# A change to a kernel

A Trainium2 kernel in raw Bass. Each change is traced through the code before it is run; then its result is given, and at the end why.

## The inputs

The reference program's inputs, by name, type and shape:

~~~text
x: float32 [2, 512, 144]
cond_1152: float32 [2, 144]
L0_cond_W_qkv: float32 [144, 432]
L0_cond_b_qkv: float32 [432]
L0_cond_W_proj: float32 [144, 144]
L0_cond_b_proj: float32 [144]
L0_cond_W_fc1: float32 [144, 576]
L0_cond_b_fc1: float32 [576]
L0_cond_W_fc2: float32 [576, 144]
L0_cond_b_fc2: float32 [144]
L0_cond_W_ada: float32 [144, 864]
L0_cond_b_ada: float32 [864]
L1_cond_Wq: float32 [144, 144]
L1_cond_Wk: float32 [144, 144]
L1_cond_Wv: float32 [144, 144]
L1_cond_Wp: float32 [144, 144]
L1_cond_bp: float32 [144]
L1_cond_W1: float32 [144, 576]
L1_cond_b1: float32 [576]
L1_cond_W2: float32 [576, 144]
L1_cond_b2: float32 [144]
L1_cond_Wa: float32 [144, 864]
L1_cond_ba: float32 [864]
~~~

## The kernel

This version passes the check below. Parts that the changes do not touch are left out, as marked.

~~~python
import concourse.bass as bass
import concourse.mybir as mybir
from contextlib import ExitStack
F32 = mybir.dt.float32
F32R = mybir.dt.float32r
BF16 = mybir.dt.bfloat16
U32 = mybir.dt.uint32
ALU = mybir.AluOpType
ACT = mybir.ActivationFunctionType
AX = mybir.AxisListType
P = 128
B, T, C = 2, 512, 144
L = 2
H = 16
D = C // H
FF = 4 * C
NT = T // P
R = C - P
NG = 4
HG = H // NG
# ... lines 21 to 28 left out
SCALE = float(D) ** -0.5
# ... lines 30 to 32 left out
Q_RUNS = [(0, 1, 3), (1, 1, 2), (2, 1, 1)]
K_RUNS = [(0, 3, 1), (0, 2, 1), (0, 1, 1)]
PRODUCTS = 6
MROW = PRODUCTS * D
# ... lines 37 to 49 stand in the diff
        if c >= 1 and c - 1 < NF:
            items.append(("tanh", l, b, c - 1))
# ... lines 52 to 62 stand in the diff
    return (qt + 1) * P if l else T
def first_query(l, kt):
    return kt * P if l else 0
def steps():
# ... lines 67 to 93 stand in the diff
            add("side", "DVE", item, 1500, *([("DVE", (*last, i)) for i in range(2)] if l or k else []))
            add("side", "POOL", item, 960, ("DVE", item))
        elif kind == "norm":
            after = [("POOL", ("stats", *item[1:]))]
            if norm:
                after += [("PE", ("hT", *norm[1:], r)) for r in range(2)]
            norm = item
            add("side", "DVE", item, 1060, *after)
        elif kind == "hT":
            k, r = rest[1:]
            add("side", "PE", item, 250 if r else 850, ("DVE", ("norm", l, b, k)))
# ... lines 105 to 123 stand in the diff
        elif kind == "tanh" and l == 0:
            add("side", "ACT", item, 520, ("DVE", ("fc1", *item[1:])))
        elif kind == "gate":
            add("side", "DVE", item, 620, ("ACT", ("fc1" if l else "tanh", *item[1:])))
    for g in range(GROUPS):
# ... lines 129 to 135 stand in the diff
        add("shift", "PE", ("mT", g), 250, ("POOL", ("msplit", g)))
        add("shift", "ACT", ("mT", g), 480, ("PE", ("mT", g)))
        add("rows", "POOL", ("mT", g), 1000, ("ACT", ("mT", g)))
        for u in range(HG * NT):
            kt = u // HG
            w = T - first_query(l, kt)
            n = g * NT + kt
            add("attend", "PE", ("scores", g, u), w / 2.4 + 60 * l, ("rows", ("mT", g)))
            add("attend", "ACT", ("scores", g, u), w / 1.2 + 60, ("PE", ("scores", g, u)),
                *([("PE", ("pv", (n - 2) // NT, (n - 2) % NT))] if n >= 2 else []))
            if u % HG == HG - 1:
                add("gather", "PE", ("pv", g, kt), w * 1.7 + 140, ("ACT", ("scores", g, u)),
                    *([("ACT", ("oT", g - 1))] if g and kt == 0 else []))
        add("gather", "ACT", ("oT", g), 480, ("PE", ("pv", g, NT - 1)), *([("PE", ("o", g - 1))] if g else []))
        add("gather", "PE", ("o", g), 450, ("ACT", ("oT", g)))
# ... lines 151 to 162 stand in the diff
    at = {q: 0 for q in queues}
    free = {engine: 0 for engine in PREFER}
    done, order = {}, {engine: [] for engine in PREFER}
    bank, before, holder = {}, {}, [(None, None)] * BANKS
    while any(at[q] < len(items) for q, items in queues.items()):
        best = None
        for engine, streams in PREFER.items():
            for rank, stream in enumerate(streams):
                q = (engine, stream)
# ... lines 172 to 181 stand in the diff
                    holds = [s == stream and i is not None and (t is None or t > start)
                             for (i, s), t in zip(holder, left)]
                    group = stream if stream in HOLD else "other"
                    others = [s not in HOLD and i is not None and (t is None or t > start)
                              for (i, s), t in zip(holder, left)]
                    calm = at["PE", "max"] == 0 or at["PE", "attend"] == len(queues["PE", "attend"])
                    used = sum(others) if group == "other" else sum(holds)
                    if used >= HOLD.get(group, 5 if calm else 2):
                        mine = [t for h, t in zip(others if group == "other" else holds, left) if h and t is not None]
# ... lines 191 to 202 left out
        start, _, engine, stream, item, k = best
        at[engine, stream] += 1
        free[engine] = done[engine, item] = start + cost[engine, item]
# ... lines 206 to 212 left out
ORDER, BANK, BEFORE = plan()
def ordinals(kinds):
    return {item: n for n, item in enumerate((item for item in SIDE if item[0] in kinds), 1)}
def two_block_kernel(nc, a, out):
    ctx = ExitStack()
    def sb(name, shape, dt=F32):
        return ctx.enter_context(nc.sbuf_tensor(name, shape, dt))
    def ps(name, shape):
        return ctx.enter_context(nc.psum_tensor(name, shape, F32))
    def sem(name):
        return ctx.enter_context(nc.semaphore(name))
    with ctx:
        ident = sb("ident", [P, P])
# ... lines 226 to 228 left out
        onesb = sb("onesb", [P, T], BF16)
        zerosb = sb("zerosb", [P, T], BF16)
        w_qk = [[sb(f"w_qk{l}{i}", [P, QK], F32R) for i in range(2)] for l in range(L)]
        w_v = [sb(f"w_v{l}", [P, C]) for l in range(L)]
        w_qkv_s = [sb(f"w_qkv_s{l}", [SR, 3 * C], F32R) for l in range(L)]
        w_fc1 = [[sb(f"w_fc1{l}{i}", [P, FF], F32R) for i in range(2)] for l in range(L)]
        w_fc1_s = [sb(f"w_fc1_s{l}", [SR, FF], F32R) for l in range(L)]
        w_proj = [sb(f"w_proj{l}", [P, C]) for l in range(L)]
        w_proj_r = [sb(f"w_proj_r{l}", [R + 1, C]) for l in range(L)]
        w_fc2 = [sb(f"w_fc2{l}", [P, NF, C]) for l in range(L)]
        g_proj = [[sb(f"g_proj{l}{b}", [P, C]) for b in range(B)] for l in range(L)]
        g_proj_r = [[sb(f"g_proj_r{l}{b}", [SR, C]) for b in range(B)] for l in range(L)]
# ... lines 241 to 248 stand in the diff
        stat = sb("stat", [P, NT, 6])
        mean = sb("mean", [P, NT, 2])
        veps = sb("veps", [P, NT])
        rstd = sb("rstd", [P, NT])
        half = sb("half", [P, NT])
        hn = sb("hn", [P, NT, C])
        hT = sb("hT", [P, T])
        hT_p = [sb(f"hT_p{i}", [P, T], F32R) for i in range(2)]
        hT_r = sb("hT_r", [R, T])
        hT_s = sb("hT_s", [SR, T], F32R)
        parts = sb("parts", [P, 3, 3, T], BF16)
        rest = sb("rest", [P, T])
        QS = [sb(f"QS{b}", [P, H, T], BF16) for b in range(B)]
        KS = [sb(f"KS{b}", [P, H, T], BF16) for b in range(B)]
# ... lines 263 to 272 left out
        aT = sb("aT", [P, T])
# ... lines 274 to 278 left out
        w_ada = [flat_xh[:, l * 6 * C:(l + 1) * 6 * C] for l in range(L)]
        w_ada_r = [flat_U[0:R + 1, l * 6 * C:(l + 1) * 6 * C] for l in range(L)]
# ... lines 281 to 283 left out
        raw_r = [[(aT[0:R + 1, 0:3 * C], OT[0:R + 1, 0:3 * C])[l],
                  g_fc2[1][l][0:R + 1, :, :].rearrange("p c n -> p (c n)")[:, 0:FF]] for l in range(L)]
        PB = [ps(f"PB{k}", [P, T]) for k in range(BANKS)]
        OB = ps("OB", [P, T])
        def bank_of(item):
# ... lines 289 to 295 stand in the diff
        fc1_in = [sem(f"fc1_in{l}") for l in range(L)]
        rows_zero = sem("rows_zero")
        filled_first = sem("filled_first")
        filled = sem("filled")
        q_zeroed = [sem(f"q_zeroed{b}") for b in range(B)]
        k_zeroed = [sem(f"k_zeroed{b}") for b in range(B)]
        filled_late = sem("filled_late")
        consts = sem("consts")
        pool_step = sem("pool_step")
        dve_step = sem("dve_step")
        th_ready = sem("th_ready")
# ... lines 307 to 313 stand in the diff
        outputs_filled = sem("outputs_filled")
        stats_ready = sem("stats_ready")
        rstd_ready = sem("rstd_ready")
        normed = sem("normed")
        bank_full = [sem(f"bank_full{k}") for k in range(BANKS)]
        bank_free = [sem(f"bank_free{k}") for k in range(BANKS)]
        high_ready = sem("high_ready")
# ... lines 321 to 327 stand in the diff
        o_ready = sem("o_ready")
        u_ready = sem("u_ready")
        t_ready = sem("t_ready")
# ... lines 331 to 333 left out
        for k in range(BANKS):
            for n, i in enumerate((i for i in ORDER["PE"] if BANK.get(i) == k), 1):
# ... lines 336 to 338 left out
        QKN = ordinals(("qk",))
        GATE = ordinals(("gate",))
        HTN = ordinals(("hT",))
        GELU_U = {i: n for n, i in enumerate((i for i in SIDE if i[0] == "fc1" and i[1] == 0), 1)}
        NSTACK = len(Q_RUNS) + len(K_RUNS)
        def full(eng, item):
            eng.wait_ge(bank_full[BANK[item]], nth[item])
        def released(eng, item):
            eng.wait_ge(bank_free[BANK[item]], nth[item])
        def attended(eng, g, kt):
            eng.wait_ge(pv_done, g * NT + kt + 1)
# ... lines 350 to 376 left out
        def _(sp):
            sp.dma_start(cond[:, 0, :], a["cond_1152"][0:P]).then_inc(cond_in, 16)
            sp.dma_start(cond_r[0:R, 0, :], a["cond_1152"][P:C]).then_inc(cond_in, 16)
# ... lines 380 to 395 stand in the diff
            sp.dma_start(raw_r[0][0][R:R + 1], row(a["L0_cond_b_qkv"])).then_inc(qkv_in[0], 16)
            sp.dma_start(w_v[0][:, :], w[0:P, QK:3 * C]).then_inc(qkv_in[0], 16)
            load_ada(0, 1)
            load_x(1)
            sp.wait_ge(filled, 1)
# ... lines 401 to 403 left out
            def load_fc1(l):
                w1, b1 = (a[n] for n in names[l][2:4])
                sp.dma_start(raw[l][1], w1[0:P, :]).then_inc(fc1_in[l], 16)
                sp.dma_start(raw_r[l][1][0:R], w1[P:C, :]).then_inc(fc1_in[l], 16)
                sp.dma_start(raw_r[l][1][R:R + 1], row(b1)).then_inc(fc1_in[l], 16)
            def load_out(l):
                wp, bp, _, _, w2, b2 = (a[n] for n in names[l])
                sp.dma_start(w_proj[l][:, :], wp[0:P, :]).then_inc(proj_in[l], 16)
                sp.dma_start(w_proj_r[l][0:R], wp[P:C, :]).then_inc(proj_in[l], 16)
                sp.dma_start(w_proj_r[l][R:R + 1], row(bp)).then_inc(proj_in[l], 16)
                sp.dma_start(w_fc2[l][:, 0:4, :], w2[0:4 * P, :].rearrange("(c p) n -> p c n", p=P)).then_inc(proj_in[l], 16)
                sp.dma_start(w_fc2[l][0:FW[4], 4, :], w2[4 * P:FF, :]).then_inc(proj_in[l], 16)
                sp.dma_start(w_fc2[l][FW[4]:FW[4] + 1, 4, :], row(b2)).then_inc(proj_in[l], 16)
            def load_rest(part):
                if part == 0:
                    load_fc1(0)
                    for i, name in enumerate(("L1_cond_Wq", "L1_cond_Wk")):
                        sp.dma_start(raw[1][0][:, i * C:(i + 1) * C], a[name][0:P, :]).then_inc(qkv_in[1], 16)
# ... lines 422 to 432 stand in the diff
                kind, *args = item
# ... lines 434 to 478 stand in the diff
            chain = [0]
            def link(ins):
# ... lines 481 to 487 stand in the diff
            link(nc.gpsimd.memset(mask_kq[:, :], 0.0))
            nc.gpsimd.affine_select(out=ident[:, :], in_=ident[:, :], compare_op=ALU.not_equal, fill=1.0,
                                    base=0, pattern=[[-1, P]], channel_multiplier=1)
            nc.gpsimd.affine_select(out=identb[:, :], in_=identb[:, :], compare_op=ALU.not_equal, fill=1.0,
                                    base=0, pattern=[[-1, P]], channel_multiplier=1)
            nc.gpsimd.memset(half[:, :], -0.5).then_inc(consts, 1)
            nc.gpsimd.affine_select(out=mask_qk[:, :], in_=mask_qk[:, :], compare_op=ALU.is_ge, fill=NEG,
                                    base=0, pattern=[[-1, P]], channel_multiplier=1)
            nc.gpsimd.affine_select(out=mask_kq[:, :], in_=mask_kq[:, :], compare_op=ALU.is_ge, fill=NEG,
                                    base=0, pattern=[[1, P]], channel_multiplier=-1).then_inc(consts, 1)
            nc.gpsimd.memset(raw_r[1][0], 0.0)
            nc.gpsimd.memset(w_qkv_s[1][:, :].bitcast(F32), 0.0)
            for l in range(L):
# ... lines 501 to 506 stand in the diff
                pool.wait_ge(gw_filled, 1)
                g = gates[l][b]
                nc.gpsimd.tensor_tensor(g_proj[l][b][:, :], w_proj[l][:, :], g[:, 0, :], ALU.mult)
                nc.gpsimd.tensor_tensor(g_proj_r[l][b][0:R + 1, :], w_proj_r[l][:, :], g[0:R + 1, 0, :], ALU.mult)
# ... lines 511 to 514 left out
            for item in ORDER["POOL"]:
                kind, *args = item
                if kind == "stats":
                    l, b, k = args
                    pool.wait_ge(stats_ready, STATS[item])
                    if STATS[item] == 1:
# ... lines 521 to 528 stand in the diff
                        link(ins)
                        for i in range(L):
                            for j in range(B):
# ... lines 532 to 535 left out
                elif kind == "wsplit":
                    l, k = args
                    pool.wait_ge(high_w, 2 * l + k + 1)
                    low_values(nc.gpsimd, l, k, link).then_inc(low_w[2 * l + k], 1)
                    pool.wait_ge(low_w[2 * l + k], 1)
# ... lines 541 to 553 left out
                elif kind == "mT":
                    g, = args
                    l, b, h = lb(g)
                    released(pool, item)
# ... lines 558 to 572 stand in the diff
                    l, k = args
                    act.wait_ge(fc1_in[l] if k else qkv_in[l], 48 if k else (96 if l else 64))
                    act.wait_ge(filled if l or k else filled_first, 1)
                    for whole, high, low in pieces(l, k):
                        nc.scalar.activation(high, whole, ACT.Copy)
                    r, s = raw_r[l][k], (w_qkv_s, w_fc1_s)[k][l]
                    if k:
                        ins = nc.scalar.activation(s[32:32 + R + 1, :], r, ACT.Copy)
# ... lines 581 to 585 left out
                elif kind == "hT":
# ... lines 587 to 589 left out
                    m = (mod_r if r else mod)[l]
                    dst, n = (hT_r, R) if r else (hT, P)
                    nc.scalar.activation(dst[:, :], bank_of(item)[0:n, :], ACT.Identity, scale=m[:, k, SC, b:b + 1],
                                         bias=m[:, k, SH, b:b + 1]).then_inc(bank_free[BANK[item]], 1)
                elif kind == "qk":
                    l, b, c = args
                    full(act, item)
                    if QKN[item] > 3:
# ... lines 598 to 605 stand in the diff
                    if g >= 2:
                        act.wait_ge(m_in[g % 2], 16 * (g // 2))
                    nc.scalar.activation(mT[:, g % 2, :], bank_of(item).bitcast(BF16)[0:3 * HG, 0:T],
                                         ACT.Copy).then_inc(bank_free[BANK[item]], 1)
                elif kind == "scores":
                    g, u = args
                    kt, j = divmod(u, HG)
                    full(act, item)
# ... lines 614 to 616 left out
                    nc.scalar.activation(probs[:, kt % 2, j, q0:T], bank_of(item)[:, q0:T],
                                         ACT.Exp, scale=SCALE).then_inc(bank_free[BANK[item]], 1)
                elif kind == "oT":
# ... lines 620 to 623 left out
                    if g == 0:
                        act.wait_ge(low_w[2], 1)
                    nc.scalar.activation(OT[:, :], OB[:, :], ACT.Copy).then_inc(o_ready, 1)
                elif kind == "aT":
                    l, b, r = args
                    full(act, item)
                    if (l, b, r) == (0, 0, 1):
                        act.wait_ge(outputs_filled, 1)
                    dst, n = (aT_r[0:R, :], R) if r else (aT[:, :], P)
                    nc.scalar.activation(dst, bank_of(item)[0:n, :], ACT.Copy).then_inc(bank_free[BANK[item]], 1)
                elif kind == "fc1":
                    l, b, c = args
                    full(act, item)
# ... lines 637 to 642 stand in the diff
                                         scale=0.5).then_inc(bank_free[BANK[item]], 1)
                elif kind == "tanh":
# ... lines 645 to 649 left out
        def _(dve):
# ... lines 651 to 658 left out
            nc.vector.tensor_scalar(cond[:, 1, :], cond[:, 0, :], 0.5, None, ALU.mult)
            nc.vector.tensor_scalar(cond_r[0:R, 1, :], cond_r[0:R, 0, :], 0.5, None, ALU.mult).then_inc(silu_ready, 1)
# ... lines 661 to 663 left out
            dve.wait_ge(th_ready, 1)
            dve.wait_ge(silu_ready, 1)
# ... lines 666 to 671 stand in the diff
            nc.vector.memset(aT_r[:, :], 1.0).then_inc(outputs_filled, 1)
            last_norm = None
            for item in ORDER["DVE"]:
                kind, *args = item
                bank = bank_of(item) if item in BANK else None
# ... lines 677 to 699 stand in the diff
                    nc.vector.tensor_copy(gates[l][b][:, :, :], bank[:, 0:2 * C].rearrange("p (k c) -> p k c", k=2)
                                          ).then_inc(bank_free[BANK[item]], 1)
                elif kind == "stats":
# ... lines 703 to 715 left out
                elif kind == "norm":
                    l, b, k = args
                    dve.wait_ge(rstd_ready, STATS[("stats", l, b, k)])
                    dve.wait_ge(stats_ready, STATS[("stats", l, b, k)])
# ... lines 720 to 727 left out
                elif kind == "hT":
                    l, b, k, r = args
                    released(dve, item)
                    if r:
                        nc.vector.tensor_copy(hT_s[64:64 + R, :], hT_r[:, :])
                        link(nc.vector.tensor_copy(hT_s[0:R, :], hT_r[:, :]))
                        nc.vector.tensor_tensor(hT_s[32:32 + R, :], hT_r[:, :], hT_s[0:R, :].bitcast(F32),
                                                ALU.subtract).then_inc(split, 1)
                    else:
                        link(nc.vector.tensor_copy(hT_p[0][:, :], hT[:, :]))
                        nc.vector.tensor_tensor(hT_p[1][:, :], hT[:, :], hT_p[0][:, :].bitcast(F32),
                                                ALU.subtract).then_inc(split, 1)
                elif kind == "qk":
                    l, b, c = args
                    w = QKW[c]
                    dve.wait_ge(high_ready, QKN[item])
                    if QKN[item] > 1:
                        dve.wait_ge(parts_ready, QKN[item] - 1)
                    hi, mid, lo = (parts[0:w, c, i, :] for i in range(3))
                    nc.vector.tensor_tensor(rest[0:w, :], bank[0:w, :], hi, ALU.subtract).then_inc(bank_free[BANK[item]], 1)
                    released(dve, item)
                    link(nc.vector.tensor_copy(mid, rest[0:w, :]))
                    nc.vector.tensor_tensor(lo, rest[0:w, :], mid, ALU.subtract).then_inc(parts_ready, 1)
                elif kind == "v":
# ... lines 752 to 755 left out
                    nc.vector.tensor_copy(V[b][:, 2 * i:2 * i + 2, :, 0:D],
                                          bank[:, 0:2 * C].rearrange("p (t h d) -> p t h d", t=2, h=H)
                                          ).then_inc(bank_free[BANK[item]], 1)
                elif kind == "max":
# ... lines 760 to 764 left out
                    nc.vector.tensor_reduce(negm[:, g % 2, qt, j:j + 1], bank[:, 0:keys_of(g // (B * NG), qt)],
                                            AX.X, ALU.max, negate=True).then_inc(bank_free[BANK[item]], 1)
                elif kind == "o":
# ... lines 768 to 770 left out
                    if l == 0 and g % NG == 0:
                        for i in ((1,) if b else (0, 2)):
                            dve.wait_ge(low_w[i], 1)
# ... lines 774 to 777 left out
                    nc.vector.tensor_tensor(at[b][:, :, h * D:(h + HG) * D].rearrange("p t (j d) -> p t j d", j=HG),
                                            o[:, :, :, 0:D], rden[:, :, :, None].to_broadcast([P, NT, HG, D]),
                                            ALU.mult).then_inc(bank_free[BANK[item]], 1)
                elif kind in ("proj", "fc2"):
# ... lines 782 to 785 left out
                    ins.then_inc(bank_free[BANK[item]], 1)
# ... lines 787 to 802 left out
        def _(pe):
            pe.wait_ge(consts, 2)
            def wide_product(bank, w, w_s, c0, n):
                cols = slice(c0, c0 + n)
                nc.tensor.matmul(bank[0:n, :], w[0][:, cols], hT_p[0][:, :], start=True, stop=False)
                nc.tensor.matmul(bank[0:n, :], w[0][:, cols], hT_p[1][:, :], start=False, stop=False)
                nc.tensor.matmul(bank[0:n, :], w[1][:, cols], hT_p[0][:, :], start=False, stop=False)
                return nc.tensor.matmul(bank[0:n, :], w_s[:, cols], hT_s[:, :], start=False, stop=True)
            for item in ORDER["PE"]:
                kind, *args = item
                if item in BEFORE:
# ... lines 814 to 844 stand in the diff
                    pe.wait_ge(normed, NORM[("norm", l, b, k)])
                    for t in range(NT):
                        src = hn[:, t, P:C] if r else hn[:, t, 0:P]
                        n = R if r else P
                        ins = nc.tensor.transpose(bank[0:n, t * P:(t + 1) * P], src, ident[:, :])
# ... lines 850 to 856 stand in the diff
                    l, b, i = args
                    for t in range(2):
                        tok = slice((2 * i + t) * P, (2 * i + t + 1) * P)
                        o = bank[:, t * C:(t + 1) * C]
                        nc.tensor.matmul(o, hT[:, tok], w_v[l][:, :], start=True, stop=False)
                        ins = nc.tensor.matmul(o, hT_s[:, tok], w_qkv_s[l][:, QK:3 * C], start=False, stop=True)
                    ins.then_inc(filled_bank, 1)
                elif kind == "max":
# ... lines 865 to 877 stand in the diff
                    ins = nc.tensor.matmul(o[:, 0:w], q, KS[b][0:KROWS, h + j, 0:w], start=True, stop=(l == 0))
                    if l:
                        ins = nc.tensor.matmul(o[:, w - P:w], identb[:, :], mask_qk[:, :], start=False, stop=True)
                    ins.then_inc(filled_bank, 1)
                elif kind == "mT":
                    g, = args
                    pe.wait_ge(msplit_ready, g + 1)
                    for t in range(NT):
                        ins = nc.tensor.transpose(bank.bitcast(BF16)[0:3 * HG, t * P:(t + 1) * P],
                                                  msp[:, t, :, :].rearrange("p s j -> p (s j)"), identb[:, :])
                    ins.then_inc(filled_bank, 1)
                elif kind == "scores":
# ... lines 890 to 899 left out
                    ins.then_inc(filled_bank, 1)
# ... lines 901 to 916 left out
                elif kind == "o":
# ... lines 918 to 921 left out
                    ins.then_inc(filled_bank, 1)
                elif kind == "aT":
                    l, b, r = args
                    released(pe, ("o", (l * B + b + 1) * NG - 1))
                    for t in range(NT):
                        src = at[b][:, t, P:C] if r else at[b][:, t, 0:P]
                        n = R if r else P
                        ins = nc.tensor.transpose(bank[0:n, t * P:(t + 1) * P], src, ident[:, :])
                    ins.then_inc(filled_bank, 1)
                elif kind == "proj":
                    l, b, i = args
                    pe.wait_ge(gated, l * B + b + 1)
                    for r in range(2):
                        released(pe, ("aT", l, b, r))
                    for t in range(2):
                        tok = slice((2 * i + t) * P, (2 * i + t + 1) * P)
                        o = bank[:, t * C:(t + 1) * C]
                        nc.tensor.matmul(o, aT[:, tok], g_proj[l][b][:, :], start=True, stop=False)
                        ins = nc.tensor.matmul(o, aT_r[:, tok], g_proj_r[l][b][:, :], start=False, stop=True)
# ... lines 941 to 947 stand in the diff
                    l, b, i = args
                    pe.wait_ge(g_ready, GATE[("gate", l, b, NF - 1)])
                    pe.wait_ge(filled_late, 1)
                    for t in range(2):
                        tok = slice((2 * i + t) * P, (2 * i + t + 1) * P)
                        for c in range(NF):
                            w = SR if c == NF - 1 else P
                            ins = nc.tensor.matmul(bank[:, t * C:(t + 1) * C], U[0:w, c, tok], g_fc2[l][b][0:w, c, :],
                                                   start=(c == 0), stop=(c == NF - 1))
                    ins.then_inc(filled_bank, 1)
# ... lines 958 to 971 left out
~~~

## The check

Each version is built for the chip and then run in the instruction-level simulator with its race detector on. The run must end, and the outputs must be finite and agree with the reference within bounds. A version can fail by a data race, a semaphore race, a deadlock, NaN or inf, wrong values, a read of memory that it has not written, or a refusal by the build. The simulator fills memory that was never written with NaN and refuses most reads of bytes that still belong to an earlier tile.

## Change 1, to the kernel above

~~~diff
--- before.py
+++ after.py
@@ -37,13 +37,11 @@
 KROWS = 96
 SH, SC, GA = 0, 1, 2
 def head_items(l, b):
-    return ([("stats", l, b, 0), ("norm", l, b, 0), ("hT", l, b, 0, 0), ("hT", l, b, 0, 1)]
-            + [("qk", l, b, c) for c in range(3)] + [("v", l, b, i) for i in range(2)])
-def ada_items(l, k):
-    return [("arow", l, k), ("acol", l, k)]
+    return ([("stats", l, b, 0), ("norm", l, b, 0), ("hT", l, b, 0, 1), ("hT", l, b, 0, 0)]
+            + [("qk", l, b, c) for c in (2, 0, 1)] + [("v", l, b, i) for i in range(2)])
 def tail_items(l, b):
     items = [("aT", l, b, 0), ("aT", l, b, 1), ("proj", l, b, 0), ("proj", l, b, 1),
-             ("stats", l, b, 1), ("norm", l, b, 1), ("hT", l, b, 1, 0), ("hT", l, b, 1, 1)]
+             ("stats", l, b, 1), ("norm", l, b, 1), ("hT", l, b, 1, 1), ("hT", l, b, 1, 0)]
     for c in range(NF + 2):
         if c < NF:
             items.append(("fc1", l, b, c))
@@ -52,11 +50,11 @@
         if c >= 2:
             items.append(("gate", l, b, c - 2))
     return items + [("fc2", l, b, 0), ("fc2", l, b, 1)]
-SIDE = ([("wsplit", 0, 0)] + ada_items(0, 0) + head_items(0, 0) + ada_items(0, 1)
-        + [("agate", 0, b) for b in range(B)] + [("wsplit", 0, 1), ("wsplit", 1, 0), ("wsplit", 1, 1)]
-        + head_items(0, 1) + ada_items(1, 0) + ada_items(1, 1) + [("agate", 1, b) for b in range(B)]
+SIDE = ([("acol", 0, 0), ("wsplit", 0, 0)] + head_items(0, 0) + head_items(0, 1)
         + tail_items(0, 0) + head_items(1, 0) + tail_items(0, 1) + head_items(1, 1)
         + tail_items(1, 0) + tail_items(1, 1))
+WEIGHTS = ([("acol", 0, 1), ("wsplit", 0, 1), ("wsplit", 1, 0), ("wsplit", 1, 1), ("acol", 1, 0), ("acol", 1, 1)]
+           + [("agate", l, b) for l in range(L) for b in range(B)])
 GROUPS = L * B * NG
 BANKS = 7
 def keys_of(l, qt):
@@ -67,27 +65,32 @@
     out = []
     def add(stream, engine, item, ns, *after):
         out.append((stream, engine, item, ns, after))
-    cost = {"arow": (1900, 520), "acol": (600, 350), "agate": (600, 370), "v": (1000, 370),
-            "proj": (1150, 370), "fc2": (2900, 370)}
+    cost = {"acol": (800, 350), "agate": (1150, 370), "v": (1000, 370), "proj": (1150, 370), "fc2": (2900, 370)}
+    loaded = {("acol", 0, 0): 5500, ("acol", 0, 1): 10000, ("wsplit", 0, 0): 7500, ("wsplit", 0, 1): 12000,
+              ("wsplit", 1, 0): 14000, ("wsplit", 1, 1): 16000, ("acol", 1, 0): 18000, ("agate", 0, 0): 9000,
+              ("agate", 1, 0): 18000}
     norm = None
-    for item in SIDE:
+    for item in SIDE + WEIGHTS:
         kind, l, *rest = item
         b = rest[0]
+        stream = "side" if item in SIDE else "weights"
         if kind in cost:
-            after = {"arow": [], "acol": [("DVE", ("arow", l, b))],
-                     "agate": [("DVE", ("arow", l, 0)), ("DVE", ("arow", l, 1))],
-                     "v": [("DVE", ("hT", l, b, 0, 1))],
-                     "proj": [("ACT", ("aT", l, b, 0)), ("ACT", ("aT", l, b, 1))],
+            after = {"acol": [], "agate": [],
+                     "v": [("DVE", ("hT", l, b, 0, 0))],
+                     "proj": [("ACT", ("aT", l, b, 0)), ("ACT", ("aT", l, b, 1)), ("POOL", ("agate", l, b))],
                      "fc2": [("DVE", ("gate", l, b, NF - 1))]}[kind]
-            add("side", "PE", item, cost[kind][0], *after)
-            add("side", "DVE", item, cost[kind][1], ("PE", item))
+            add(stream, "PE", item, cost[kind][0], *after, loaded.get(item, 0))
+            add(stream, "DVE", item, cost[kind][1], ("PE", item))
             if kind == "agate":
-                add("side", "POOL", item, 3200, ("DVE", item))
+                add(stream, "POOL", item, 3200, ("DVE", item), 50000)
             if kind == "fc2" and l == L - 1:
                 add("side", "SP", item, 500, ("DVE", item))
         elif kind == "wsplit":
-            add("side", "ACT", item, 1600)
-            add("side", "POOL" if rest + [l] != [0, 0] else "DVE", item, 3500 if rest + [l] != [0, 0] else 1100, ("ACT", item))
+            add(stream, "ACT", item, 1700, loaded[item])
+            if stream == "side":
+                add(stream, "DVE", item, 1100, ("ACT", item))
+            else:
+                add(stream, "POOL", item, 6500 if b else 3500, ("ACT", item), 25000)
         elif kind == "stats":
             k = rest[1]
             last = ("proj", l, b) if k else ("fc2", l - 1, b)
@@ -105,19 +108,19 @@
             add("side", "ACT", item, 660, ("PE", item), ("DVE", ("acol", l, k)))
             add("side", "DVE", item, 1350 if r else 1050, ("ACT", item))
         elif kind == "qk":
-            add("side", "PE", item, 860, ("DVE", ("hT", l, b, 0, 1)))
+            add("side", "PE", item, 860, ("DVE", ("hT", l, b, 0, 0)), ("POOL", ("wsplit", l, 0)) if l else ("DVE", ("wsplit", 0, 0)))
             add("side", "ACT", item, 480, ("PE", item))
             add("side", "DVE", item, 1700, ("ACT", item))
             c = rest[1]
-            after = [("PE", ("scores", (b + 1) * NG - 1, 15))] if l and c == 2 else []
-            add("side", "SP", item, 500 if c < 2 else 6500, ("DVE", item), *after)
+            after = [("PE", ("scores", (b + 1) * NG - 1, 15))] if l and c < 2 else []
+            add("side", "SP", item, (4500, 6000, 900)[c], ("DVE", item), *after)
         elif kind == "aT":
             add("side", "PE", item, 250 if rest[1] else 450, ("DVE", ("o", (l * B + b + 1) * NG - 1)))
             add("side", "ACT", item, 480, ("PE", item))
         elif kind == "fc1":
             c = rest[1]
-            mlp = [("DVE", ("gate", *((l, 0) if b else (l - 1, 1)), c))] if l or b else []
-            add("side", "PE", item, 860, ("DVE", ("hT", l, b, 1, 1)))
+            mlp = [("DVE", ("gate", *((l, 0) if b else (l - 1, 1)), c))] if l or b else [("POOL", ("wsplit", 1, 1)), ("PE", ("agate", 1, B - 1))]
+            add("side", "PE", item, 860, ("DVE", ("hT", l, b, 1, 0)), ("POOL", ("wsplit", l, 1)))
             add("side", "ACT", item, 960, ("PE", item), *mlp)
             if l == 0:
                 add("side", "DVE", item, 1000, ("ACT", item))
@@ -129,7 +132,7 @@
         l, b = g // (B * NG), g // NG % B
         for u in range(HG * NT):
             w = keys_of(l, u % NT)
-            add("max", "PE", ("max", g, u), w / 2.4 + 60 * l, ("SP", ("qk", l, b, 2)))
+            add("max", "PE", ("max", g, u), w / 2.4 + 60 * l, ("SP", ("qk", l, b, 1)))
             add("max", "DVE", ("max", g, u), w / 0.96 + 65, ("PE", ("max", g, u)),
                 *([("POOL", ("msplit", g - 2))] if g >= 2 else []))
         add("shift", "POOL", ("msplit", g), 900, ("DVE", ("max", g, 15)), *([("PE", ("mT", g - 1))] if g else []))
@@ -151,12 +154,12 @@
         add("gather", "DVE", ("o", g), 500, ("PE", ("o", g)))
     return out
 READER = {"hT": "ACT", "qk": "DVE", "fc1": "ACT", "aT": "ACT", "mT": "ACT", "scores": "ACT"}
-PREFER = {"PE": ("shift", "gather", "side", "attend", "max"), "ACT": ("shift", "gather", "side", "attend"),
-          "DVE": ("gather", "side", "max"), "POOL": ("rows", "shift", "side"), "SP": ("side",)}
+PREFER = {"PE": ("shift", "gather", "side", "attend", "max", "weights"), "ACT": ("shift", "gather", "side", "attend", "weights"),
+          "DVE": ("gather", "side", "max", "weights"), "POOL": ("rows", "shift", "side", "weights"), "SP": ("side",)}
 HOLD = {"attend": 3, "max": 2}
 HANDOVER = 220
 def plan():
-    queues, cost, after = {}, {}, {}
+    queues, cost, after, inf = {}, {}, {}, float("inf")
     for stream, engine, item, ns, follows in steps():
         queues.setdefault((engine, stream), []).append(item)
         cost[engine, item], after[engine, item] = ns, follows
@@ -172,10 +175,17 @@
                 if q not in queues or at[q] == len(queues[q]):
                     continue
                 item = queues[q][at[q]]
-                ends = [done.get(("POOL", x) if e == "rows" else (e, x)) for e, x in after[engine, item]]
-                if None in ends:
+                ends = []
+                for follow in after[engine, item]:
+                    if isinstance(follow, int):
+                        ends.append(follow)
+                    elif follow[0] == "rows":
+                        ends.append(done.get(("POOL", follow[1]), inf) + 2000 + HANDOVER)
+                    else:
+                        ends.append(done.get(follow, inf) + HANDOVER)
+                start = max([free[engine], *ends])
+                if start == inf:
                     continue
-                start = max([free[engine], *(t + HANDOVER + 2000 * (e == "rows") for t, (e, _) in zip(ends, after[engine, item]))])
                 k = None
                 if engine == "PE" and item[0] != "pv":
                     left = [None if i is None else done.get((READER.get(i[0], "DVE"), i)) for i, _ in holder]
@@ -241,8 +251,8 @@
         g_fc2 = [[sb(f"g_fc2{l}{b}", [P, NF, C]) for b in range(B)] for l in range(L)]
         cond = sb("cond", [P, 4, B])
         cond_r = sb("cond_r", [R + 1, 4, B])
-        ada_row = [sb(f"ada_row{l}", [B, 6 * C]) for l in range(L)]
-        pick = sb("pick", [B, B, P])
+        cond_w = sb("cond_w", [P, B, P])
+        cond_wr = sb("cond_wr", [R + 1, B, P])
         mod = [sb(f"mod{l}", [P, 2, 2, B]) for l in range(L)]
         mod_r = [sb(f"mod_r{l}", [R, 2, 2, B]) for l in range(L)]
         X = [sb(f"X{b}", [P, NT, C]) for b in range(B)]
@@ -289,7 +299,7 @@
             return PB[BANK[item]][:, :]
         scratch = nc.dram_tensor("qk_parts", [L, B, 2, 3, D, H, T], BF16, kind="Internal").ap()
         cond_in = sem("cond_in")
-        ada_in = [[sem(f"ada_in{l}{k}") for k in range(2)] for l in range(L)]
+        ada_in = [[sem(f"ada_in{l}{k}") for k in range(2 - l)] for l in range(L)]
         x_in = [sem(f"x_in{b}") for b in range(B)]
         qkv_in = [sem(f"qkv_in{l}") for l in range(L)]
         proj_in = [sem(f"proj_in{l}") for l in range(L)]
@@ -307,7 +317,7 @@
         silu_ready = sem("silu_ready")
         high_w = sem("high_w")
         low_w = [sem(f"low_w{l}{k}") for l in range(L) for k in range(2)]
-        pick_ready = sem("pick_ready")
+        wide_ready = sem("wide_ready")
         split = sem("split")
         gw_filled = sem("gw_filled")
         gated = sem("gated")
@@ -321,7 +331,6 @@
         parts_ready = sem("parts_ready")
         parts_out = sem("parts_out")
         stacked = [[sem(f"stacked{p}{i}") for i in range(2)] for p in range(L * B)]
-        ones_in = sem("ones_in")
         msplit_ready = sem("msplit_ready")
         m_in = [sem(f"m_in{i}") for i in range(2)]
         pv_done = sem("pv_done")
@@ -380,16 +389,16 @@
             row = lambda v: v.rearrange("(a n) -> a n", a=1)
             ada = [("L0_cond_W_ada", "L0_cond_b_ada"), ("L1_cond_Wa", "L1_cond_ba")]
             qkv = [[("L0_cond_W_qkv", i * C) for i in range(3)], [("L1_cond_Wq", 0), ("L1_cond_Wk", 0), ("L1_cond_Wv", 0)]]
-            def load_ada(l, k):
-                w, bias = (a[n] for n in ada[l])
-                cols = slice(k * 3 * C, (k + 1) * 3 * C)
+            def load_ada(l, k, n=1):
+                w, bias = (a[name] for name in ada[l])
+                cols = slice(k * 3 * C, (k + n) * 3 * C)
                 sp.dma_start(w_ada[l][:, cols], w[0:P, cols]).then_inc(ada_in[l][k], 16)
                 sp.dma_start(w_ada_r[l][0:R, cols], w[P:C, cols]).then_inc(ada_in[l][k], 16)
                 sp.dma_start(w_ada_r[l][R:R + 1, cols], row(bias)[:, cols]).then_inc(ada_in[l][k], 16)
             def load_x(b):
                 sp.dma_start(X[b][:, :, :], a["x"][b].rearrange("(t p) c -> p t c", p=P)).then_inc(x_in[b], 16)
+            load_x(0)
             load_ada(0, 0)
-            load_x(0)
             w = a["L0_cond_W_qkv"]
             sp.dma_start(raw[0][0], w[0:P, 0:QK]).then_inc(qkv_in[0], 16)
             sp.dma_start(raw_r[0][0][0:R], w[P:C, :]).then_inc(qkv_in[0], 16)
@@ -422,11 +431,10 @@
                     for i, name in enumerate(("L1_cond_Wq", "L1_cond_Wk", "L1_cond_Wv")):
                         sp.dma_start(raw_r[1][0][0:R, i * C:(i + 1) * C], a[name][P:C, :]).then_inc(qkv_in[1], 16)
                     load_fc1(1)
+                    load_ada(1, 0, 2)
                 else:
                     load_out(0)
                     sp.dma_start(w_v[1][:, :], a["L1_cond_Wv"][0:P, :]).then_inc(qkv_in[1], 16)
-                    load_ada(1, 0)
-                    load_ada(1, 1)
                     load_out(1)
             load_rest(0)
             for item in ORDER["SP"]:
@@ -434,45 +442,44 @@
                 if kind == "qk":
                     l, b, c = args
                     sp.wait_ge(parts_ready, QKN[item])
-                    if c < 2:
-                        sp.dma_start(scratch[l, b, c, :, 0:D - 1].rearrange("s d h t -> (d h) s t"),
-                                     parts[:, c, :, :]).then_inc(parts_out, 16)
+                    if c == 2:
+                        for i in range(2):
+                            sp.dma_start(scratch[l, b, i, :, D - 1].rearrange("s h t -> h s t"),
+                                         parts[i * H:(i + 1) * H, 2, :, :]).then_inc(parts_out, 16)
                         continue
-                    for i in range(2):
-                        sp.dma_start(scratch[l, b, i, :, D - 1].rearrange("s h t -> h s t"),
-                                     parts[i * H:(i + 1) * H, 2, :, :]).then_inc(parts_out, 16)
-                    sp.wait_ge(parts_out, 64 * (QKN[item] // 3))
-                    sp.wait_ge(rows_zero, 2)
-                    if l == 0:
-                        sp.wait_ge(q_zeroed[b], 1)
-                        sp.wait_ge(k_zeroed[b], 1)
+                    sp.dma_start(scratch[l, b, c, :, 0:D - 1].rearrange("s d h t -> (d h) s t"),
+                                 parts[:, c, :, :]).then_inc(parts_out, 16)
+                    sp.wait_ge(parts_out, 64 * (l * B + b) + 48 + 16 * c)
+                    if c == 0:
+                        sp.wait_ge(rows_zero, 2)
+                    if l:
+                        full(sp, ("scores", (b + 1) * NG - 1, HG * NT - 1))
                     else:
-                        full(sp, ("scores", (b + 1) * NG - 1, HG * NT - 1))
+                        sp.wait_ge((k_zeroed if c else q_zeroed)[b], 1)
+                    dst, runs = (KS[b], K_RUNS) if c else (QS[b], Q_RUNS)
+                    if l == 0 and c:
+                        sp.dma_start(dst[MROW:MROW + 3, :, :],
+                                     onesb[0:3, None, :].to_broadcast([3, H, T])).then_inc(stacked[b][0], 16)
                     for i, (h0, h1) in enumerate(((0, HG), (HG, H))):
                         done = stacked[l * B + b][i]
-                        for dst, which, runs in ((QS[b], 0, Q_RUNS), (KS[b], 1, K_RUNS)):
-                            row0 = 0
-                            for first, n, times in runs:
-                                src = scratch[l, b, which, first:first + n, :, h0:h1, :]
-                                if times > 1:
-                                    src = src.to_broadcast([times, D, h1 - h0, T])
-                                rows = D * n * times
-                                sp.dma_start(dst[row0:row0 + rows, h0:h1, :], src).then_inc(done, 16)
-                                row0 += rows
-                        if l:
-                            sp.dma_start(QS[b][MROW:MROW + 3, h0:h1, :],
+                        row0 = 0
+                        for first, n, times in runs:
+                            src = scratch[l, b, c, first:first + n, :, h0:h1, :]
+                            if times > 1:
+                                src = src.to_broadcast([times, D, h1 - h0, T])
+                            rows = D * n * times
+                            sp.dma_start(dst[row0:row0 + rows, h0:h1, :], src).then_inc(done, 16)
+                            row0 += rows
+                        if l and c == 0:
+                            sp.dma_start(dst[MROW:MROW + 3, h0:h1, :],
                                          zerosb[0:3, None, :].to_broadcast([3, h1 - h0, T])).then_inc(done, 16)
-                        elif i == 0:
-                            sp.dma_start(KS[b][MROW:MROW + 3, :, :],
-                                         onesb[0:3, None, :].to_broadcast([3, H, T])).then_inc(ones_in, 16)
-                    if l == 0 and b == 0:
+                    if (l, b, c) == (0, 0, 1):
                         load_rest(1)
                 elif kind == "fc2":
                     l, b, i = args
                     released(sp, item)
                     sp.dma_start(out[b, 2 * i * P:2 * (i + 1) * P, :].rearrange("(t p) c -> p t c", p=P),
                                  X[b][:, 2 * i:2 * i + 2, :]).then_inc(stored, 16)
-            sp.wait_ge(ones_in, 32)
             sp.wait_ge(stored, 16 * 2 * B)
         @block.gpsimd
         def _(pool):
@@ -481,7 +488,6 @@
                 chain[0] += 1
                 ins.then_inc(pool_step, 1)
                 pool.wait_ge(pool_step, chain[0])
-            nc.gpsimd.memset(zerosb[:, :], 0.0).then_inc(rows_zero, 1)
             nc.gpsimd.memset(ident[:, :], 0.0)
             nc.gpsimd.memset(identb[:, :], 0.0)
             nc.gpsimd.memset(mask_qk[:, :], 0.0)
@@ -501,6 +507,7 @@
                 ins = nc.gpsimd.memset(w_fc1_s[l][:, :].bitcast(F32), 0.0)
             ins.then_inc(filled, 1)
             nc.gpsimd.memset(onesb[0:3, :], 1.0).then_inc(rows_zero, 1)
+            nc.gpsimd.memset(zerosb[0:3, :], 0.0).then_inc(rows_zero, 1)
             def gate_weights(l, b):
                 released(pool, ("agate", l, b))
                 pool.wait_ge(proj_in[l], 16 * 6)
@@ -521,8 +528,9 @@
                         pool.wait_ge(consts, 1)
                     nc.gpsimd.tensor_tensor(rstd[:, :], veps[:, :], half[:, :], ALU.pow).then_inc(rstd_ready, 1)
                     if STATS[item] == 1:
-                        nc.gpsimd.memset(KS[0][0:KROWS, :, :].bitcast(U32), 0).then_inc(k_zeroed[0], 1)
-                        nc.gpsimd.memset(KS[1][0:KROWS, :, :].bitcast(U32), 0).then_inc(k_zeroed[1], 1)
+                        for i in range(B):
+                            nc.gpsimd.memset(QS[i][0:KROWS, :, :].bitcast(U32), 0).then_inc(q_zeroed[i], 1)
+                            nc.gpsimd.memset(KS[i][0:KROWS, :, :].bitcast(U32), 0).then_inc(k_zeroed[i], 1)
                         for i in range(L):
                             for j in range(B):
                                 ins = nc.gpsimd.memset(g_proj_r[i][j][:, :], 0.0)
@@ -558,15 +566,9 @@
                     pool.dma_start(QS[b][MROW:MROW + 3, h:h + HG, :], mT[:, g % 2, :]).then_inc(m_in[g % 2], 16)
         @block.scalar
         def _(act):
-            act.wait_ge(rows_zero, 1)
-            def zero_queries(b):
-                nc.scalar.activation(QS[b][0:KROWS, :, :].bitcast(F32),
-                                     zerosb[0:KROWS, None, :].to_broadcast([KROWS, H, T]).bitcast(F32),
-                                     ACT.Copy).then_inc(q_zeroed[b], 1)
             act.wait_ge(silu_ready, 1)
             nc.scalar.activation(cond[:, 2, :], cond[:, 1, :], ACT.Tanh)
             nc.scalar.activation(cond_r[0:R, 2, :], cond_r[0:R, 1, :], ACT.Tanh).then_inc(th_ready, 1)
-            zero_queries(0)
             for item in ORDER["ACT"]:
                 kind, *args = item
                 if kind == "wsplit":
@@ -598,8 +600,6 @@
                         act.wait_ge(parts_out, 64 * ((QKN[item] - 1) // 3))
                     w = QKW[c]
                     nc.scalar.activation(parts[0:w, c, 0, :], bank_of(item)[0:w, :], ACT.Copy).then_inc(high_ready, 1)
-                    if QKN[item] == 3:
-                        zero_queries(1)
                 elif kind == "mT":
                     g, = args
                     full(act, item)
@@ -637,6 +637,10 @@
                     last_use = ("gate", *before(l, b), c)
                     if last_use in GATE:
                         act.wait_ge(g_ready, GATE[last_use])
+                    if (l, b, c) == (0, 0, 0):
+                        act.wait_ge(low_w[3], 1)
+                        full(act, ("acol", 1, 1))
+                        full(act, ("agate", 1, B - 1))
                     w = FW[c]
                     nc.scalar.activation(U[0:w, c, :], bank_of(item)[0:w, :], ACT.Tanh if l else ACT.Square, scale=0.5)
                     nc.scalar.activation(xh[0:w, c, :], bank_of(item)[0:w, :], ACT.Copy,
@@ -666,6 +670,11 @@
             nc.vector.scalar_tensor_tensor(cond[:, 3, :], cond[:, 2, :], 1.0, cond[:, 1, :], ALU.add, ALU.mult)
             nc.vector.scalar_tensor_tensor(cond_r[0:R, 3, :], cond_r[0:R, 2, :], 1.0, cond_r[0:R, 1, :],
                                            ALU.add, ALU.mult).then_inc(silu_ready, 1)
+            dve.wait_ge(silu_ready, 2)
+            for b in range(B):
+                nc.vector.tensor_copy(cond_w[:, b, :], cond[:, 3, b:b + 1].to_broadcast([P, P]))
+                ins = nc.vector.tensor_copy(cond_wr[:, b, :], cond_r[:, 3, b:b + 1].to_broadcast([R + 1, P]))
+            ins.then_inc(wide_ready, 1)
             for b in range(B):
                 nc.vector.memset(V[b][:, :, :, D:VW], 1.0)
             nc.vector.memset(OB[:, :], 0.0)
@@ -677,23 +686,13 @@
                 if kind == "wsplit":
                     dve.wait_ge(high_w, 1)
                     low_values(nc.vector, 0, 0, lambda ins: None).then_inc(low_w[0], 1)
-                elif kind == "arow":
-                    l, k = args
-                    full(dve, item)
-                    nc.vector.tensor_copy(ada_row[l][:, k * 3 * C:(k + 1) * 3 * C],
-                                          bank[0:B, 0:3 * C]).then_inc(bank_free[BANK[item]], 1)
                 elif kind == "acol":
                     l, k = args
                     full(dve, item)
-                    for dst, n, at0 in ((mod[l], P, 0), (mod_r[l], R, 4)):
+                    for dst, n, at0 in ((mod[l], P, 0), (mod_r[l], R, 2 * B)):
                         nc.vector.tensor_copy(dst[:, k, SH, :], bank[0:n, at0:at0 + B])
                         ins = nc.vector.tensor_scalar(dst[:, k, SC, :], bank[0:n, at0 + B:at0 + 2 * B], 1.0, None, ALU.add)
                     ins.then_inc(bank_free[BANK[item]], 1)
-                    if (l, k) == (0, 0):
-                        dve.wait_ge(consts, 1)
-                        for b in range(B):
-                            ins = nc.vector.tensor_copy(pick[:, b, :], ident[0:B, b:b + 1].to_broadcast([B, P]))
-                        ins.then_inc(pick_ready, 1)
                 elif kind == "agate":
                     l, b = args
                     full(dve, item)
@@ -814,31 +813,26 @@
                     released(pe, BEFORE[item])
                 bank = bank_of(item) if item in BANK else None
                 filled_bank = bank_full[BANK[item]] if item in BANK else None
-                if kind == "arow":
+                if kind == "acol":
                     l, k = args
                     pe.wait_ge(silu_ready, 2)
-                    pe.wait_ge(ada_in[l][k], 48)
-                    cols = slice(k * 3 * C, (k + 1) * 3 * C)
-                    nc.tensor.matmul(bank[0:B, 0:3 * C], cond[:, 3, :], w_ada[l][:, cols], start=True, stop=False)
-                    nc.tensor.matmul(bank[0:B, 0:3 * C], cond_r[:, 3, :], w_ada_r[l][:, cols],
-                                     start=False, stop=True).then_inc(filled_bank, 1)
-                elif kind == "acol":
-                    l, k = args
-                    released(pe, ("arow", l, k))
-                    for s in range(2):
-                        c0 = (3 * k + s) * C
-                        nc.tensor.transpose(bank[:, s * B:(s + 1) * B], ada_row[l][:, c0:c0 + P], ident[0:B, 0:B])
-                        ins = nc.tensor.transpose(bank[0:R, (2 + s) * B:(3 + s) * B], ada_row[l][:, c0 + P:c0 + C],
-                                                  ident[0:B, 0:B])
+                    pe.wait_ge(ada_in[l][0 if l else k], 48)
+                    for r, n in enumerate((P, R)):
+                        for s in range(2):
+                            cols = slice((3 * k + s) * C + r * P, (3 * k + s) * C + r * P + n)
+                            o = bank[0:n, (2 * r + s) * B:(2 * r + s + 1) * B]
+                            nc.tensor.matmul(o, w_ada[l][:, cols], cond[:, 3, :], start=True, stop=False)
+                            ins = nc.tensor.matmul(o, w_ada_r[l][:, cols], cond_r[:, 3, :], start=False, stop=True)
                     ins.then_inc(filled_bank, 1)
                 elif kind == "agate":
                     l, b = args
-                    pe.wait_ge(pick_ready, 1)
+                    pe.wait_ge(wide_ready, 1)
                     for k in range(2):
-                        released(pe, ("arow", l, k))
+                        pe.wait_ge(ada_in[l][0 if l else k], 48)
                         c0 = (3 * k + GA) * C
-                        ins = nc.tensor.matmul(bank[:, k * C:(k + 1) * C], pick[:, b, :], ada_row[l][:, c0:c0 + C],
-                                               start=True, stop=True)
+                        o = bank[:, k * C:(k + 1) * C]
+                        nc.tensor.matmul(o, cond_w[:, b, :], w_ada[l][:, c0:c0 + C], start=True, stop=False)
+                        ins = nc.tensor.matmul(o, cond_wr[:, b, :], w_ada_r[l][:, c0:c0 + C], start=False, stop=True)
                     ins.then_inc(filled_bank, 1)
                 elif kind == "hT":
                     l, b, k, r = args
@@ -850,7 +844,7 @@
                     ins.then_inc(filled_bank, 1)
                 elif kind == "qk":
                     l, b, c = args
-                    pe.wait_ge(split, HTN[("hT", l, b, 0, 1)])
+                    pe.wait_ge(split, HTN[("hT", l, b, 0, 0)])
                     pe.wait_ge(low_w[2 * l], 1)
                     wide_product(bank, w_qk[l], w_qkv_s[l], c * P, QKW[c]).then_inc(filled_bank, 1)
                 elif kind == "v":
@@ -865,13 +859,8 @@
                     g, u = args
                     l, b, h = lb(g)
                     j, qt = divmod(u, NT)
-                    if u == 0:
-                        if g % NG == 0:
-                            pe.wait_ge(stacked[g // NG][0], 16 * (NSTACK + (l > 0)))
-                        elif g % NG == 1:
-                            pe.wait_ge(stacked[g // NG][1], 16 * (NSTACK + (l > 0)))
-                    if l == 0 and u == 0 and g % NG == 0:
-                        pe.wait_ge(ones_in, 16 * (b + 1))
+                    if u == 0 and g % NG < 2:
+                        pe.wait_ge(stacked[g // NG][g % NG], 16 * (NSTACK + (l or g % NG == 0)))
                     w = keys_of(l, qt)
                     o = bank
                     q = QS[b][0:KROWS, h + j, qt * P:(qt + 1) * P]
@@ -941,7 +930,7 @@
                     ins.then_inc(filled_bank, 1)
                 elif kind == "fc1":
                     l, b, c = args
-                    pe.wait_ge(split, HTN[("hT", l, b, 1, 1)])
+                    pe.wait_ge(split, HTN[("hT", l, b, 1, 0)])
                     pe.wait_ge(low_w[2 * l + 1], 1)
                     wide_product(bank, w_fc1[l], w_fc1_s[l], c * P, FW[c]).then_inc(filled_bank, 1)
                 elif kind == "fc2":
~~~

### Trace

1. Hunks in order.
- `head_items`/`tail_items`: hT r=1 before r=0, and qk chunks in order 2, 0, 1.
- `SIDE`/`WEIGHTS`: `arow` is dropped. acol, agate and three wsplits move to a new stream.
- `steps`: new costs, `loaded` start times, and changed follow lists for agate, proj, qk and fc1.
- max now follows SP qk 1. `PREFER` gains "weights", and `plan` accepts integer follows.
- Buffers: `ada_row` and `pick` go; `cond_w` and `cond_wr` come.
- Semaphores: `ada_in[1]` has one entry, `pick_ready` becomes `wide_ready`, `ones_in` goes.
- SP: `load_x(0)` now comes before `load_ada(0, 0)`, `load_ada(1, 0, 2)` moves into part 0, and qk is stacked separately for Q and K.
- Pool: `zerosb` memset shrinks to 3 rows, and QS zeroing moves here from ACT.
- ACT: `zero_queries` is removed, and fc1 (0,0,0) gets three waits.
- DVE: wide copies are added; `arow` and `pick` are removed.
- PE: acol and agate are computed directly; `stacked` and `split` waits change.

2. `parts_out`. Per (l, b) the SP items are c=2 (+32), c=0 (+16), c=1 (+16). The wait is `64 * (l * B + b) + 48 + 16 * c`. For (0,0) it is 48 at c=0, with exactly 48 issued, and 64 at c=1. For (1,1) it is 240, then 256. Each wait equals everything issued so far, so no later DMA can fill the count. ACT reuses `parts` after `64 * ((QKN[item] - 1) // 3)`, which is 64 for ordinals 4 to 6. These counts agree.

3. `stacked`. At l=0, i=0: Q gives 3, ones 1, K 3, which is 7. PE waits for 16*(6+1). At i=1 it is 6, and `g % NG == 0` is false, so 16*6. At l=1 each half gets 3+1+3 = 7, and the `l` term adds 1. All match.

4. Rows 54 to 56. `KS[b]` ones are issued after `k_zeroed[b]`, and `QS[b]` stacking after `q_zeroed[b]`. `rows_zero` 2 now covers ones and zeros, both memset by Pool before its item loop. `zerosb` is read only at `zerosb[0:3`, since the full-height reader `zero_queries` is gone.

5. hT order. `split` rises at r=1, then at r=0, and qk and fc1 wait on `HTN[(..., 0)]`, now the later ordinal. PE's transposes for a new hT come after the previous readers on PE, where matmuls complete in program order. ACT's `full` therefore covers the overwrite of `hT`.

6. New matmuls. acol: `w_ada[l][:, cols]` is [128, n], the moving operand `cond[:, 3, :]` is [128, 2], and the output is [n, 2]. Output columns are 0:2, 2:4, 4:6 and 6:8. DVE reads `at0` = 0 and 2B = 4, which matches. Groups in the bank run one after another; each start clears only bits, and the earlier pairs are already finished. agate: `cond_w[:, b, :]` is [128,128] against [128,144], two column ranges in one bank, also sequential. `cond_w` is written by DVE before `wide_ready`. No fault here.

7. Overwrite of `w_ada` (inside `flat_xh`/`flat_U`) by fc1 (0,0,0). ACT waits full on acol (1,1) and agate (1,1). The latter is the last item of `WEIGHTS` on PE, so every reader precedes it. This closes.

8. Which waits of the moved wsplits does the plan know about? ACT's code is `act.wait_ge(fc1_in[l] if k else qkv_in[l], 48 if k else (96 if l else 64))`. For ("wsplit", 1, 0) that is `qkv_in[1]` ≥ 96. Increments on `qkv_in[1]` in the printed loads: part 0 does Wq and Wk into `raw[1][0]` (2) and three rows into `raw_r[1][0]` (3), which is 80. The sixth is `sp.dma_start(w_v[1][:, :], ...).then_inc(qkv_in[1], 16)`, in the `else` branch, part 1. The total is 96, exactly the wait. Lines 401 to 403 are left out; a further load there would make the total 112, so 96 fits no extra one.

9. When does part 1 run? `if (l, b, c) == (0, 0, 1): load_rest(1)`, at the end of SP's item qk (0,0,1). That item begins with `sp.wait_ge(parts_ready, QKN[item])`, QKN = 3. `parts_ready` 3 needs DVE qk (0,0,1), which waits `high_ready` 3, raised by ACT's qk (0,0,1). So ACT must execute qk (0,0,1) before wsplit (1,0). Before the change, one "side" queue had wsplit (1,0) behind `head_items(0, 0)`, which ensured this. Does the new plan keep it?

10. The follow list for that step is `add(stream, "ACT", item, 1700, loaded[item])`, only the integer 14000. Nothing names the SP or ACT qk. The order thus rests on planned times.

11. Planned times, side stream, each engine's queue in order:
- PE acol (0,0) 5500 to 6300; DVE 6520 to 6870.
- ACT wsplit (0,0) 7500 to 9200; DVE 9420 to 10520.
- DVE stats (0,0,0) sits behind these in its queue: 10520 to 12020. Pool 12240 to 13200. DVE norm 13420 to 14480.
- PE hT r=1 14700 to 14950, r=0 to 15800. ACT hT 15170 and 16020.
- DVE hT r=1 16050 to 17400, r=0 to 18450.
- PE qk c=2 from 18670, c=0 to 20390, c=1 to 21250. ACT qk c=1 at 21470.

12. ACT weights stream: wsplit (0,1) at 12000 to 13700; wsplit (1,0) at max(13700, 14000) = 14000; wsplit (1,1) at 16000 or soon after. At 14000 the next ACT side item starts only at 15170. The selection key is partly in lines 191 to 202, but `start, _, engine, ... = best` puts the start first. wsplit (1,0) therefore enters `ORDER["ACT"]` before hT (0,0,0,1), and about 7 µs before qk (0,0,1). Rank cannot overturn a gap of this size under an earliest-start rule.

13. Machine run. ACT does wsplit (0,0), wsplit (0,1), then stops at `qkv_in[1]` ≥ 96 with the value at 80. DVE's hT waits `released(dve, item)` from ACT and never proceeds. PE qk waits `split`. SP, at qk (0,0,2), waits `parts_ready` 1. It never reaches (0,0,1), so `w_v[1]` is never loaded. The cycle is ACT → SP → DVE → ACT, independent of actual speeds, as each engine's program is fixed.

14. Remaining places. ACT's oT(0) waits `low_w[2]`, planned much later than the wsplits, so it adds no separate cycle. QS zeroing on Pool at the first stats is earlier than before for `QS[1]`; whether `raw` shares those bytes is in lines left out.

15. Weighing: the circular wait is met early and on every schedule, before any output. The counts in steps 2 to 7 hold. The one softness is the hidden tie rule of the planner. The forecast is a hang with ACT stuck in wsplit (1,0).

Verdict before the run: it deadlocks (chance of passing: 7 in 100).

### Result

The version deadlocked.

~~~text
DeadlockException: Deadlock detected!
simulate(): machine quiescent with 23 timeline(s) still parked — deadlock:
  core 0 I-1642: parked on SemWait { wait: SyncWait { sync_type: semaphore, id: 147, ant_name: Some("bank_free2"), wait_mode: sem_ge_imm, wait_value: Some(1), wait_reg: None }, receive_overhead_ns: 7 }
  core 0 I-255: parked on SemWait { wait: SyncWait { sync_type: semaphore, id: 135, ant_name: Some("stats_ready"), wait_mode: sem_ge_imm, wait_value: Some(2), wait_reg: None }, receive_overhead_ns: 35 }
[cut]
~~~

## Trying a fix

Steps 8 to 13 found it: ACT waits for `qkv_in[1]` 96 in wsplit (1,0). The cut message shows likely followers, `bank_free2` 1 (an hT release) and `stats_ready` 2. The repair must issue `w_v[1]`'s load in part 0, keeping the new weight order.

~~~diff
--- before.py
+++ after.py
@@ -431,9 +431,9 @@
                     for i, name in enumerate(("L1_cond_Wq", "L1_cond_Wk", "L1_cond_Wv")):
                         sp.dma_start(raw_r[1][0][0:R, i * C:(i + 1) * C], a[name][P:C, :]).then_inc(qkv_in[1], 16)
+                    sp.dma_start(w_v[1][:, :], a["L1_cond_Wv"][0:P, :]).then_inc(qkv_in[1], 16)
                     load_fc1(1)
                     load_ada(1, 0, 2)
                 else:
                     load_out(0)
-                    sp.dma_start(w_v[1][:, :], a["L1_cond_Wv"][0:P, :]).then_inc(qkv_in[1], 16)
                     load_out(1)
             load_rest(0)
~~~

All six `qkv_in[1]` increments now precede SP's item loop, so 96 arrives without ACT's qk items. `w_v[1]` is a buffer of its own, and the count is unchanged. `proj_in` still rests on part 1, but Pool's agate is planned from 50000, well after SP qk (0,0,1). The remaining risk is an aliasing race or a second order fault in left-out lines that the early hang hid. Chance of passing: 80 in 100.

The patched version passed the check.

The run confirms that issuing the `w_v[1]` load in part 0 removes the deadlock. It does not show which instructions the two printed waits belong to, and the patched version was not run on a chip. The patch cures the fault and adds no wait. It gives up only the load's later place on SP. Another place to mend it is the plan, where wsplit (1,0) on ACT could follow SP's qk (0,0,1).

## Why change 1 failed

The deciding rule comes from the code: each engine's order is fixed when the kernel is built, and a wait needs every load it counts. In the first kernel wsplit (1,0) stood behind `head_items(0, 0)` in the one "side" queue, which protected the wait.

A chip would hang too: the Trainium skill's page "Debugging Trainium Hangs" lists unsatisfiable semaphore waits as a cause.

The trace in hindsight. The forecast was right. Steps 8 to 10 decided it, and the patched version bears them out.

Step 1 is too wide at "acol, agate and three wsplits move to a new stream": ("acol", 0, 0) stays in `SIDE`; only the other three acol items move. The forecast does not rest on this.

Step 11 is false at "ACT hT 15170 and 16020": wsplit (1,0) holds ACT from 14000 to 15700, so they start at 15700 and, at the earliest, 16360. "DVE hT r=1 16050 to 17400, r=0 to 18450" is false with it: at the earliest r=1 runs from 16580 to 17930 and r=0 to 18980. "PE qk c=2 from 18670" is then 19200 at the earliest (16360+220+1350+1050+220), and "ACT qk c=1 at 21470" at least 22000. Step 12's "about 7 µs" is at least 8, and its "starts only at 15170" is 15700 once wsplit is placed. The order stands.

Step 12 rested on an earliest-start rule partly in left-out lines; the deadlock supports it. Step 14's doubt about `raw` stays unseen, though the patched version keeps that zeroing and passes.

To carry over. When items move to a queue that a planner orders by assumed load times, count the semaphore increments each wait needs and find where the last one is issued. If that issue point depends on work of the waiting engine, then as long as the wait counts that load, something must keep that work ahead of the wait, such as one shared queue or a dependency in the plan, or the load must move earlier.
